# A change to a kernel

A Trainium2 kernel in raw Bass. Each change is traced through the code before it is run; then its result is given, and at the end why.

## The inputs

The reference program's inputs, by name, type and shape:

~~~text
x: float32 [64, 32, 256]
cond_2048: float32 [64, 256]
L0_cond_ada_w: float32 [256, 1536]
L0_cond_ada_b: float32 [1536]
L0_cond_qkv_w: float32 [256, 6144]
L0_cond_qkv_b: float32 [6144]
L0_cond_out_w: float32 [2048, 256]
L0_cond_out_b: float32 [256]
L0_cond_ffn_w1: float32 [256, 1024]
L0_cond_ffn_b1: float32 [1024]
L0_cond_ffn_w2: float32 [1024, 256]
L0_cond_ffn_b2: float32 [256]
L1_cond_W_ih: float32 [256, 768]
L1_cond_W_hh: float32 [256, 768]
L1_cond_b_ih: float32 [768]
L1_cond_b_hh: float32 [768]
L2_cond_rms_weight: float32 [256]
L2_cond_Wk: float32 [256, 256]
L2_cond_Wo: float32 [256, 256]
L2_cond_ln_gamma: float32 [256]
L2_cond_ln_beta: float32 [256]
L3_cond_coupling: float32 [256, 256]
L3_cond_bias: float32 [256]
~~~

## The kernel

This version passes the check below. Parts that the changes do not touch are left out, as marked.

~~~python
import numpy as np
import concourse.bass as bass
from concourse import mybir
F32 = mybir.dt.float32
F32R = mybir.dt.float32r
BF16 = mybir.dt.bfloat16
ACT = mybir.ActivationFunctionType
ALU = mybir.AluOpType
AX = mybir.AxisListType
P = 128
B, T, D = 64, 32, 256
KC = D // P
TOK = B * T
NG = 4
GT = TOK // NG
GB = B // NG
NT = GT // P
BT = P // T
HEADS, DH = 16, 128
NU = 4
HU = HEADS // NU
INNER = HEADS * DH
MLP = 4 * D
MC = MLP // P
NBLK, BLK = 8, T // 8
# ... lines 26 to 32 stand in the diff
                  ("b_hh", 6), ("rms_w", 2), ("ln_gamma", 2), ("ln_beta", 2), ("l3_bias", 2)):
    VEC[_name] = _at
    _at += _n
NVEC = _at
# ... lines 37 to 45 stand in the diff
          "Z3", "w3", "R", "B3", "M3", "e4", "q4",
          "Z4", "S3", "w4", "B4", "S4", "p_raw", "q_raw", "q", "p", "e1")
RK_POOL = ("Ea", "Eb", "h_row", "R1", "R1t", "d_row", "S1", "S1b", "g_row", "S2")
POOL_DVE = ("score_vec", "wo_sum", "wqr", "keys0", "keys1", "wo_mean", "wo_c", "rms_inv", "score", "score_max", "score_sub",
            "sum", "recip", "att_mul0", "att_sum0", "att0", "att_mul1", "att_sum1", "att1")
RK_START = 3
def at(step, events, name):
    return step * len(events) + events.index(name) + 1
def build(nc, xT, cond, ada_w, qkv_w, out_w, ffn_w1, ffn_w2, w_ih, w_hh, wk, wo, coup, vecs, out):
# ... lines 55 to 63 left out
    def row(at_, *tiles):
        made = []
        for name, shape, dtype in tiles:
            t, at_ = place(name, shape, dtype, at_)
            made.append(t)
        return (*made, at_)
    with ctx:
        x_all, ada, vec, cnd, ones, eps_t, gb, idle, perm = row(
# ... lines 72 to 75 left out
        (wo_hi, wo_lo, stage, xc, sq, rs, x_hi, x_lo, qk, V, Pr, BD, o_hi, o_lo, mx, sm, a_end) = row(
            a_w, ("wo_hi", [P, HEADS, D], F32R), ("wo_lo", [P, HEADS, D], F32R), ("stage", [P, 3, HU * DH], F32),
            ("xc", [P, KC, GT], F32), ("sq", [P, KC, GT], F32), ("rs", [P, GT], F32),
            ("x_hi", [P, KC, GT], F32R), ("x_lo", [P, KC, GT], F32R),
            ("qk", [P, 2, 2, GT], F32), ("V", [P, NT, HU * DH], F32), ("Pr", [P, NT * HU, T], F32),
            ("BD", [P, NT * HU, P], F32), ("o_hi", [P, 2, GT], F32R), ("o_lo", [P, 2, GT], F32R),
# ... lines 82 to 84 left out
        (f1_raw, f2_raw, f1_hi, f1_lo, f2_hi, f2_lo, m_hi, m_lo, g_hi, g_lo, f_w) = row(
            perm, ("f1_raw", [P, KC, MLP], F32), ("f2_raw", [P, MC, D], F32),
            ("f1_hi", [P, KC, MLP], F32R), ("f1_lo", [P, KC, MLP], F32R),
            ("f2_hi", [P, MC, D], F32R), ("f2_lo", [P, MC, D], F32R),
            ("m_hi", [P, KC, GT], F32R), ("m_lo", [P, KC, GT], F32R),
            ("g_hi", [P, MC, GT], F32R), ("g_lo", [P, MC, GT], F32R))
        assert f_w <= a_w
        (xtb, xtb_end) = row(a_w, ("xtb", [P, KC, T + 1, B], F32))
        (xorig, fc, fsq, frs, gel, ysc, ih_raw, hh, ih_hi, ih_lo, wk_sb, wo_sb, cp, blk, blk_part, f_end) = row(
            xtb_end, ("xorig", [P, KC, TOK], F32), ("fc", [P, KC, GT], F32),
            ("fsq", [P, KC, GT], F32), ("frs", [P, GT], F32), ("gel", [P, 2, GT], F32), ("ysc", [P, GT], F32),
            ("ih_raw", [P, KC, 3 * D], F32), ("hh", [P, KC, 3 * D], F32),
# ... lines 97 to 106 stand in the diff
            ("wqr", [P, KC, P], F32), ("s_rs", [P, NBLK * B], F32), ("s_sc", [P, NBLK, B], F32),
            ("s_at", [P, NBLK, B], F32), ("s_mx", [P, 2, B], F32), ("s_wb", [P, NBLK, B], F32),
            ("att", [P, KC, B], F32), ("wo_c", [P, KC, D], F32), ("wo_m", [P, KC], F32))
        assert g_end <= a_w and l_end <= a_w
        RKN = ("q", "th", "qsq", "w", "Bk", "Z", "e_a", "e_b", "e_c", "e_d", "M", "Ea", "Eb", "R1", "R",
               "R1t", "S1", "S1b", "S2", "S3", "S4", "pr", "p", "third", "g_row", "h_row", "d_row", "qraw", "q2", "q3", "q4")
        rk = {}
        off = xtb_end
        for n in RKN:
            rk[n], off = place("rk_" + n, [P, KC, B], F32, off)
        assert off <= xtb_end + 16 * KB
        ps = ctx.enter_context(nc.psum_tensor("ps", [P, 8, 512], F32))
        PJ = (0, 1)
        SB = 2
# ... lines 121 to 126 stand in the diff
        ld_x, ld_x0, ld_v, ld_ada = sem("ld_x"), sem("ld_x0"), sem("ld_v"), sem("ld_ada")
        ld_w = [sem(f"ld_w{i}") for i in range(2)]
        ld_ffn = [sem(f"ld_ffn{i}") for i in range(2)]
        ld_stage, ld_late = sem("ld_stage"), sem("ld_late")
        consts, ada_mm, ada_dn, w_hi0, w_rdy, pool_w, wo_rdy = (sem(n) for n in (
            "consts", "ada_mm", "ada_dn", "w_hi0", "w_rdy", "pool_w", "wo_rdy"))
        ln_pe, ln_dve, ln_act, ln_pool, x1_hi, x1_lo = (sem(n) for n in (
            "ln_pe", "ln_dve", "ln_act", "ln_pool", "x1_hi", "x1_lo"))
        proj_done, act_evac, dve_evac, scores_done, soft, exp_done = (sem(n) for n in (
            "proj_done", "act_evac", "dve_evac", "scores_done", "soft", "exp_done"))
        pv_done, ohi_done, olo_done, out_done, gate_done = (sem(n) for n in (
            "pv_done", "ohi_done", "olo_done", "out_done", "gate_done"))
        l2_pe, l2_dve, l2_act, l2_pool, m_hi_s, m_lo_s, fw_hi, fw_lo = (sem(n) for n in (
# ... lines 140 to 151 stand in the diff
            return vec[:, VEC[name] + i:VEC[name] + i + 1]
        def ada_rows(which, g, c=None):
            lo = 2 * which
            bs = bass.ds(g * GB, GB) if not isinstance(g, int) else slice(g * GB, g * GB + GB)
            if c is not None:
                return ada[:, lo + c, bs].unsqueeze(2).to_broadcast([P, GB, T])
            return ada[:, lo:lo + 2, bs].unsqueeze(3).to_broadcast([P, KC, GB, T])
        def group(tile, g, c=None):
            ts = bass.ds(g * GT, GT) if not isinstance(g, int) else slice(g * GT, g * GT + GT)
            return tile[:, :, ts] if c is None else tile[:, c, ts]
        def by_batch(ap):
            return ap.rearrange("p (b t) -> p b t", t=T)
        def quarter(tile, j, c=None):
            rows = tile[:, :, 8 * j:8 * j + 8, :]
# ... lines 166 to 175 stand in the diff
        block = ctx.enter_context(nc.Block())
        @block.sync
        def _(sp):
            sp.dma_start(vec[:, :], vecs).then_inc(ld_v, 16)
            sp.dma_start(cnd[:, :, :], cond).then_inc(ld_v, 16)
            sp.dma_start(x_all[:, :, 0:GT], xT[:, :, 0:GT]).then_inc(ld_x0, 16)
            sp.dma_start(ada_sb[:, :, :], ada_w).then_inc(ld_ada, 16)
            sp.dma_start(BD[:, 0:12, :].rearrange("p a b -> p (a b)"), qkv_w[0, :, 0, :]).then_inc(ld_w[0], 16)
            sp.dma_start(stage[:, :, :].rearrange("p a b -> p (a b)"), qkv_w[0, :, 1, :]).then_inc(ld_w[1], 16)
            sp.dma_start(x_all[:, :, GT:TOK], xT[:, :, GT:TOK]).then_inc(ld_x, 16)
# ... lines 186 to 199 left out
            sp.wait_ge(proj_done, 12 * NU * NG)
            sp.dma_start(f1_raw[:, :, :], ffn_w1).then_inc(ld_ffn[0], 16)
            sp.dma_start(f2_raw[:, :, :], ffn_w2).then_inc(ld_ffn[1], 16)
            sp.wait_ge(gate_done, 1 + len(GATE) * NG)
            sp.wait_ge(out_done, 1 + HEADS * NG)
            sp.dma_start(xorig[:, :, :], xT).then_inc(ld_late, 16)
            sp.dma_start(ih_raw[:, :, :], w_ih).then_inc(ld_late, 16)
            sp.dma_start(hh[:, :, :], w_hh).then_inc(ld_late, 16)
# ... lines 208 to 210 left out
            for i in range(4):
                sp.wait_ge(rk_out, 1 + 8 * (i + 1))
                sp.dma_start(out[:, :, 8 * i:8 * i + 8, :], xtb[:, :, 8 * i:8 * i + 8, :]).then_inc(stored, 16)
            sp.wait_ge(stored, 64)
        @block.tensor
        def _(pe):
            start_counts(pe, "pe")
            def three(out_, pairs, first=True, last=True):
                n = 3 * len(pairs)
                i = 0
                for lh, ll, rh, rl in pairs:
                    for lhsT, rhs in ((lh, rh), (ll, rh), (lh, rl)):
                        r = pe.matmul(out_, lhsT, rhs, start=first and i == 0, stop=last and i == n - 1)
                        i += 1
                return r
# ... lines 226 to 239 left out
            def proj(n, ng, u, piece):
                kind, i = piece
                p = {"q": 2 * i, "k": 2 * i + 1, "v": 8 + i}[kind]
                if p == 0:
                    if u == 0:
                        pe.wait_ge(x1_lo, ng + 1)
# ... lines 246 to 251 left out
                if kind == "v":
                    ts = slice(i * P, i * P + P)
# ... lines 254 to 281 left out
            def head_sum(U, u, h, g):
                pe.wait_ge(olo_done, 1 + 4 * U + h + 1)
                if h == 0:
                    pe.wait_ge(pool_w, 6 * (u + 1) if u < 3 else 20)
                    if u == 0:
                        pe.wait_ge(gate_done, 1 + len(GATE) * g)
# ... lines 288 to 292 left out
                r.then_inc(out_done, 1)
# ... lines 294 to 308 left out
            def run(order, U, u, g, project):
                n = U + 1 if U is not None else 0
                ng = 0 if U is None else g if u < NU - 1 else g + 1
# ... lines 312 to 324 left out
            def l2_mean(g):
                pe.wait_ge(gate_done, 1 + len(GATE) * (g + 1))
                if not isinstance(g, int) or g:
                    pe.wait_ge(l2_act, 2 * g)
                else:
                    pe.wait_ge(ln_act, 2 * NG)
# ... lines 331 to 334 left out
            def attention(g, last):
                for u in range(NU):
                    U = NU * g + u
# ... lines 338 to 349 left out
            def ffn(g, last):
                pe.wait_ge(m_lo_s, g + 1)
                for m in range(MC):
# ... lines 353 to 356 left out
                    pe.wait_ge(gel_done, 1 + 2 * (MC * g + max(m - 1, 0)))
                    ms = slice(m * P, m * P + P)
                    three(ps[:, PJ[m % 2], :], [(f1_hi[:, c, ms], f1_lo[:, c, ms], m_hi[:, c, :], m_lo[:, c, :])
                                                for c in range(KC)]).then_inc(up_done, 1)
                for c in range(KC):
                    pe.wait_ge(fgate, 1 + KC * g)
                    pe.wait_ge(gate_done, 1 + len(GATE) * NG)
                    pe.wait_ge(fw_lo, 2)
                    cs = slice(c * P, c * P + P)
                    for m in range(MC):
                        if c == 0:
                            pe.wait_ge(glo_done, 1 + MC * g + m + 1)
                        r = three(ps[:, YB[c], :], [(f2_hi[:, m, cs], f2_lo[:, m, cs], g_hi[:, m, :], g_lo[:, m, :])],
                                  first=m == 0, last=m == MC - 1)
                    r.then_inc(down_done, 1)
            pe.wait_ge(fw_lo, 1)
            with pe.Fori(0, NG - 1) as g:
                ffn(g, False)
            ffn(NG - 1, True)
# ... lines 376 to 411 stand in the diff
                                  start=k == 0, stop=k == KC - 1)
                r.then_inc(p_keys, 1)
            def mean_mm(j, bank):
                for c in range(KC):
                    r = pe.matmul(ps[:, bank, :], ones[:, :], xtb[:, c, 8 * j:8 * j + 8, :].rearrange("p t b -> p (t b)"),
                                  start=c == 0, stop=c == KC - 1)
                r.then_inc(p_mean, 1)
            pe.wait_ge(blk_done, 3 * NBLK)
# ... lines 420 to 423 left out
            for k in range(KC):
                pe.wait_ge(p_dve, at(0, POOL_DVE, f"keys{k}"))
                r = pe.matmul(ps[:, SB, :], wqr[:, k, :], keys[:, k, :], start=k == 0, stop=k == KC - 1)
            r.then_inc(p_pe, 1)
            for k in range(KC):
                pe.wait_ge(p_act, k + 1)
                r = pe.matmul(ps[:, OB[0], :], ones[:, :], keys2[:, k, :], start=k == 0, stop=k == KC - 1)
            r.then_inc(p_pe, 1)
# ... lines 432 to 434 left out
            pe.wait_ge(p_dve, at(0, POOL_DVE, "att1"))
# ... lines 436 to 439 left out
            r.then_inc(p_pe, 1)
            for j in range(4):
                pe.wait_ge(p_sq, j + 1)
# ... lines 443 to 446 left out
                r.then_inc(p_var, 1)
# ... lines 448 to 458 left out
        def _(act):
# ... lines 460 to 465 left out
            def ln_sqrt(g):
# ... lines 467 to 469 left out
                act.activation(rs[:, :], ps[:, TB, :], ACT.Sqrt, bias=eps_t[:, 0:1]).then_inc(ln_act, 1)
# ... lines 471 to 475 left out
            def query(n, u, h):
# ... lines 477 to 481 left out
                act.activation(qk[:, 0, h % 2, :], ps[:, PJ[0], :], ACT.Identity,
                               bias=col("qkv_b", HU * u + h)).then_inc(act_evac, 1)
            def value(n, i):
                act.wait_ge(proj_done, 12 * n + 8 + i + 1)
                if not (isinstance(n, int) and n == 0):
                    act.wait_ge(pv_done, 1 + 4 * n)
                act.activation(V[:, i, :], ps[:, PJ[0], :], ACT.Copy).then_inc(act_evac, 1)
            def exp(U):
                act.wait_ge(soft, len(SOFT) * U + 2)
                act.activation(Pr[:, :, :], Pr[:, :, :], ACT.Exp, scale=DH ** -0.5).then_inc(exp_done, 1)
            def out_high(U, u, h):
                act.wait_ge(pv_done, 1 + 4 * U + h + 1)
                act.wait_ge(out_done, 1 + 4 * U + max(h - 1, 0))
                act.activation(o_hi[:, h % 2, :], ps[:, OB[h % 2], :], ACT.Identity,
                               bias=col("qkv_b", 2 * HEADS + HU * u + h)).then_inc(ohi_done, 1)
# ... lines 497 to 514 left out
            def l2_sqrt(g):
# ... lines 516 to 518 left out
                act.activation((rs if isinstance(g, int) and g == 0 else frs)[:, :], ps[:, TB, :], ACT.Sqrt, bias=eps_t[:, 0:1]).then_inc(l2_act, 1)
            def m_high(g):
# ... lines 521 to 523 left out
                else:
                    act.wait_ge(proj_done, 12 * NU * NG)
                act.activation(m_hi[:, :, :], (xc if isinstance(g, int) and g == 0 else fc)[:, :, :], ACT.Copy).then_inc(m_hi_s, 1)
            def attention(g, last):
                for u in range(NU):
                    U = NU * g + u
# ... lines 530 to 561 left out
            def ffn(g, last):
                for m in range(MC):
                    act.wait_ge(up_done, MC * g + m + 1)
                    act.wait_ge(glo_done, 1 + MC * g + max(m - 1, 0))
                    act.activation(gel[:, m % 2, :], ps[:, PJ[m % 2], :], ACT.Gelu,
                                   bias=col("ffn_b1", m)).then_inc(gel_done, 1)
                    act.wait_ge(down_done, 1 + KC * g)
                    act.activation(g_hi[:, m, :], ps[:, PJ[m % 2], :], ACT.Gelu,
                                   bias=col("ffn_b1", m)).then_inc(gel_done, 1)
# ... lines 571 to 579 left out
            act.activation(f2_hi[:, :, :], f2_raw[:, :, :], ACT.Copy).then_inc(fw_hi, 1)
            with act.Fori(0, NG - 1) as g:
                ffn(g, False)
            ffn(NG - 1, True)
            act.wait_ge(ld_late, 96)
            act.activation(ih_hi[:, :, :], ih_raw[:, :, :], ACT.Copy).then_inc(iw_hi, 1)
            act.wait_ge(down_done, 1 + KC * NG)
            for c in range(KC):
                act.wait_ge(ffn_out, 1 + 4 * (NG - 1) + 2 * c + 2)
# ... lines 589 to 618 stand in the diff
            act.wait_ge(p_pe, 2)
            act.activation(s_rs[:, :], ps[:, OB[0], :], ACT.Sqrt, bias=eps_t[:, 0:1]).then_inc(p_act, 1)
            act.wait_ge(p_dve, at(0, POOL_DVE, "score_sub"))
            act.activation(s_at[:, :, :], s_at[:, :, :], ACT.Exp).then_inc(p_act, 1)
            def squares(j):
                act.wait_ge(p_y, j + 1)
                act.activation(quarter(yt2, j), quarter(yt, j), ACT.Square).then_inc(p_sq, 1)
            def deviation(j):
                act.wait_ge(p_var, j + 1)
                act.activation(frs4[:, 8 * j:8 * j + 8, :].rearrange("p t b -> p (t b)"), ps[:, VAR_BANK[j], :], ACT.Sqrt,
                               bias=eps_t[:, 0:1]).then_inc(p_dev, 1)
            def affine(j):
                act.wait_ge(*((p_norm, j + 1) if j < 3 else (p_norm3, 1)))
                for c in range(KC):
                    r = act.activation(quarter(yt, j, c), quarter(yt, j, c), ACT.Identity, scale=col("ln_gamma", c),
                                       bias=col("ln_beta", c))
                r.then_inc(p_aff, 1)
# ... lines 636 to 647 left out
            with act.Fori(0, T) as t:
                for k in range(4):
                    qk_ = rk[("q", "q2", "q3", "q4")[k]]
                    if k:
                        act.wait_ge(rk_dve, RK_START + at(t, RK_DVE, ("q2", "q3", "q4")[k - 1]))
                    else:
                        act.wait_ge(rk_dve, RK_START + len(RK_DVE) * t - 2)
                    act.activation(rk["th"][:, :, :], qk_[:, :, :], ACT.Tanh).then_inc(rk_act, 1)
                    act.activation(rk["qsq"][:, :, :], qk_[:, :, :], ACT.Square).then_inc(rk_act, 1)
        @block.vector
        def _(dve):
# ... lines 659 to 662 left out
            def ln_center(g):
# ... lines 664 to 666 left out
                dve.tensor_tensor(xc[:, :, :], group(x_all, g),
                                  ps[:, TB, :].unsqueeze(1).to_broadcast([P, KC, GT]), ALU.subtract).then_inc(ln_dve, 1)
# ... lines 669 to 674 left out
            def key(n, u, h):
# ... lines 676 to 678 left out
                dve.tensor_scalar(qk[:, 1, h % 2, :], ps[:, PJ[1], :], col("qkv_b", HEADS + HU * u + h), None,
                                  ALU.add).then_inc(dve_evac, 1)
            def value(n, i):
                dve.wait_ge(proj_done, 12 * n + 8 + i + 1)
                if not (isinstance(n, int) and n == 0):
                    dve.wait_ge(pv_done, 1 + 4 * n)
                dve.tensor_copy(V[:, i, :], ps[:, PJ[1], :]).then_inc(dve_evac, 1)
            def out_low(U, u, h):
                dve.wait_ge(ohi_done, 4 * U + h + 1)
                dve.scalar_tensor_tensor(o_lo[:, h % 2, :], ps[:, OB[h % 2], :], col("qkv_b", 2 * HEADS + HU * u + h),
                                         o_hi[:, h % 2, :].bitcast(F32), ALU.add, ALU.subtract).then_inc(olo_done, 1)
            def soft_wait(U, name):
                dve.wait_ge(soft, at(U, SOFT, name))
            S = ps[:, SB, :].rearrange("p (a s) -> p a s", s=T)
            whole = [P, NT * HU, T]
            def soft_a(U):
# ... lines 695 to 697 left out
                dve.tensor_tensor(Pr[:, :, :], S, mx[:, :].unsqueeze(2).to_broadcast(whole), ALU.subtract).then_inc(soft, 1)
            def soft_b(U):
# ... lines 700 to 704 left out
                dve.tensor_tensor(Pr[:, :, :], Pr[:, :, :], sm[:, :].unsqueeze(2).to_broadcast(whole), ALU.mult).then_inc(soft, 1)
            def soft_c(U):
                soft_wait(U, "norm")
                dve.wait_ge(pv_done, 1 + 4 * U)
                for j in range(BT):
                    js = slice(j * T, j * T + T)
                    dve.transpose(BD[js, :, js], Pr[js, :, :]).then_inc(soft, 1)
# ... lines 712 to 724 left out
            def gate(g):
                scratch = Pr[:, :, :].rearrange("p a s -> p (a s)")
                dve.wait_ge(out_done, 1 + 16 * g + 16)
                for c in range(KC):
                    if c:
                        dve.wait_ge(gate_done, 1 + at(g, GATE, "add0"))
                    dve.scalar_tensor_tensor(by_batch(scratch), by_batch(ps[:, YB[c], :]), col("out_b", c),
                                             ada_rows(GATE1, g, c), ALU.add, ALU.mult).then_inc(gate_done, 1)
                    dve.wait_ge(gate_done, 1 + at(g, GATE, f"gate{c}"))
                    dve.tensor_tensor(group(x_all, g, c), group(x_all, g, c), scratch, ALU.add).then_inc(gate_done, 1)
# ... lines 735 to 757 left out
            def attention(g, last):
                for u in range(NU):
                    U = NU * g + u
# ... lines 761 to 800 left out
            def ffn(g, last):
                for m in range(MC):
                    dve.wait_ge(gel_done, 1 + 2 * (MC * g + m) + 2)
                    dve.tensor_tensor(g_lo[:, m, :], gel[:, m % 2, :], g_hi[:, m, :].bitcast(F32),
                                      ALU.subtract).then_inc(glo_done, 1)
# ... lines 806 to 811 left out
                for c in range(KC):
                    dve.wait_ge(down_done, 1 + KC * g + c + 1)
                    dve.wait_ge(ffn_out, 1 + 4 * g + 2 * c)
                    dve.scalar_tensor_tensor(by_batch(ysc[:, :]), by_batch(ps[:, YB[c], :]), col("ffn_b2", c),
                                             ada_rows(GATE2, g, c), ALU.add, ALU.mult).then_inc(fgate, 1)
            dve.wait_ge(fw_hi, 2)
            dve.tensor_tensor(f2_lo[:, :, :], f2_raw[:, :, :], f2_hi[:, :, :].bitcast(F32), ALU.subtract).then_inc(fw_lo, 1)
            with dve.Fori(0, NG - 1) as g:
                ffn(g, False)
            ffn(NG - 1, True)
            dve.wait_ge(iw_hi, 1)
            dve.tensor_tensor(ih_lo[:, :, :], ih_raw[:, :, :], ih_hi[:, :, :].bitcast(F32), ALU.subtract).then_inc(iw_lo, 1)
            dve.wait_ge(down_done, 1 + KC * NG)
            dve.wait_ge(glo_done, 1 + MC * NG)
# ... lines 826 to 870 stand in the diff
                dve.wait_ge(p_dve, at(0, POOL_DVE, name))
            def center(j):
                dve.wait_ge(p_mean, j + 1)
                dve.tensor_tensor(quarter(yt, j), quarter(xtb, j),
                                  ps[:, MEAN_BANK[j], :].unsqueeze(1).to_broadcast([P, KC, GT]), ALU.subtract).then_inc(p_cen, 1)
            spread = [P, NBLK, B]
            step("score_vec", dve.tensor_tensor(s_mx[:, 0, 0:KC], vec[:, VEC["rms_w"]:VEC["rms_w"] + KC], cnd[:, :, 1], ALU.mult))
            step("wo_sum", dve.reduce_sum(wo_m[:, :], wo_sb[:, :, :], axis=AX.X))
            done("score_vec")
            step("wqr", dve.tensor_copy(wqr[:, :, :], s_mx[:, 0, 0:KC].unsqueeze(2).to_broadcast([P, KC, P])))
            for c in range(KC):
                dve.wait_ge(p_keys, 2)
                step(f"keys{c}", dve.tensor_copy(keys[:, c, :], ps[:, PJ[c], :]))
            done("wo_sum")
            step("wo_mean", dve.tensor_scalar(wo_m[:, :], wo_m[:, :], 1.0 / D, None, ALU.mult))
            done("wo_mean")
            step("wo_c", dve.tensor_tensor(wo_c[:, :, :], wo_sb[:, :, :], wo_m[:, :].unsqueeze(2).to_broadcast([P, KC, D]),
# ... lines 888 to 890 left out
            dve.wait_ge(p_act, 3)
            step("rms_inv", dve.reciprocal(s_rs[:, :], s_rs[:, :]))
            done("rms_inv")
            dve.wait_ge(p_pe, 1)
# ... lines 895 to 901 left out
            dve.wait_ge(p_act, 4)
# ... lines 903 to 914 left out
            dve.wait_ge(p_pe, 3)
            for j in range(4):
                dve.wait_ge(p_cen, j + 1)
# ... lines 918 to 921 left out
                r.then_inc(p_y, 1)
            def inverse(j):
                f4 = frs4[:, 8 * j:8 * j + 8, :]
                dve.wait_ge(p_dev, j + 1)
                dve.reciprocal(f4, f4).then_inc(p_inv, 1)
            for j in range(4):
                inverse(j)
            dve.wait_ge(p_inv, 4)
            dve.tensor_tensor(quarter(yt, 3), quarter(yt, 3), by_row(frs4, 3), ALU.mult).then_inc(p_norm3, 1)
            dve.tensor_copy(rk["q"][:, :, :], cnd[:, :, :])
            dve.wait_ge(rk_pool, 2)
            dve.tensor_tensor(rk["e_a"][:, :, :], rk["d_row"][:, :, :], cnd[:, :, :], ALU.subtract).then_inc(rk0, 1)
            dve.wait_ge(p_aff, 4)
            dve.tensor_tensor(quarter(xtb, 3), quarter(xtb, 3), quarter(yt, 3), ALU.add).then_inc(rk0, 1)
# ... lines 936 to 938 left out
            with dve.Fori(0, T) as t:
                def mine(name):
                    dve.wait_ge(rk_dve, RK_START + at(t, RK_DVE, name))
                def pool(name):
                    dve.wait_ge(rk_pool, 2 + at(t, RK_POOL, name))
# ... lines 944 to 947 left out
                def inc(r):
                    r.then_inc(rk_dve, 1)
# ... lines 950 to 953 left out
                for k in range(3):
# ... lines 955 to 957 left out
                    else:
                        dve.wait_ge(rk_dve, RK_START + len(RK_DVE) * t)
# ... lines 960 to 997 left out
        def _(pool):
            start_counts(pool, "pool")
            TT, TS = pool.tensor_tensor, pool.tensor_scalar
            def modulate(buf, factors, which_scale, which_shift, g, s_dve, s_pool):
                pool.wait_ge(s_dve, 2 * g + 2)
                TT(buf[:, :, :], buf[:, :, :], factors[:, :].unsqueeze(1).to_broadcast([P, KC, GT]), ALU.mult).then_inc(s_pool, 1)
# ... lines 1004 to 1014 left out
            def split(hi, lo, src):
                nonlocal n
                pool.wait_ge(ld_stage, 16 * (n + 1))
                TS(hi, src, 1.0, 0.0, ALU.mult, ALU.add).then_inc(pool_w, 1)
                pool.wait_ge(pool_w, 2 * n + 1)
                TT(lo, src, hi.bitcast(F32), ALU.subtract).then_inc(pool_w, 1)
# ... lines 1021 to 1029 left out
            with pool.Fori(1, NG) as g:
                modulate(xc, rs, SCALE1, SHIFT1, g, ln_dve, ln_pool)
            def finish(g):
                for c in range(KC):
                    pool.wait_ge(fgate, 1 + KC * g + c + 1)
                    TT(ysc[:, :], ysc[:, :], group(x_all, g, c), ALU.add).then_inc(ffn_out, 1)
                    if c == 0:
                        pool.wait_ge(ld_late, 96)
                    pool.wait_ge(ffn_out, 1 + 4 * g + 2 * c + 1)
                    dst = xtb[:, c, 0:T, bass.ds(g * GB, GB)] if not isinstance(g, int) else xtb[:, c, 0:T, g * GB:g * GB + GB]
                    TT(dst.rearrange("p t b -> p b t"), by_batch(ysc[:, :]), by_batch(group(xorig, g, c)),
                       ALU.add).then_inc(ffn_out, 1)
            modulate(xc, rs, SCALE2, SHIFT2, 0, l2_dve, l2_pool)
            with pool.Fori(0, NG - 1) as g:
                modulate(fc, frs, SCALE2, SHIFT2, g + 1, l2_dve, l2_pool)
# ... lines 1045 to 1084 stand in the diff
                TT(quarter(yt, j), quarter(yt, j), by_row(frs4, j), ALU.mult).then_inc(p_norm, 1)
            def add_in(j):
                pool.wait_ge(p_aff, j + 1)
                TT(quarter(xtb, j), quarter(xtb, j), quarter(yt, j), ALU.add).then_inc(p_add, 1)
            normalise(0)
            normalise(1)
            add_in(0)
            normalise(2)
            pool.memset(rk["third"][:, :, :], 1 / 3)
            r_ = {n: rk[n][:, :, :] for n in rk}
            l3_bias = vec[:, VEC["l3_bias"]:VEC["l3_bias"] + KC].unsqueeze(2).to_broadcast([P, KC, B])
            pool.wait_ge(p_add, 1)
            TT(r_["d_row"], xtb[:, :, 0, :], l3_bias, ALU.add).then_inc(rk_pool, 1)
            pool.wait_ge(rk_pool, 1)
            TS(r_["g_row"], r_["d_row"], A_P * BETA, -A_P * ALPHA, ALU.mult, ALU.add).then_inc(rk_pool, 1)
# ... lines 1100 to 1102 left out
            pool.wait_ge(p_add, 3)
            with pool.Fori(0, T) as t:
                def at_step(tile, i):
                    return tile[:, :, bass.ds(i, 1), :].rearrange("p c t b -> p c (t b)")
                def dve_(name):
                    pool.wait_ge(rk_dve, RK_START + at(t, RK_DVE, name))
                def mine(name):
                    pool.wait_ge(rk_pool, 2 + at(t, RK_POOL, name))
                pool.wait_ge(rk_dve, RK_START + len(RK_DVE) * t)
                pool.wait_ge(rk_pool, 2 + len(RK_POOL) * t)
                TT(r_["Ea"], r_["e_a"], r_["g_row"], ALU.add).then_inc(rk_pool, 1)
                mine("Ea")
                TT(r_["Eb"], r_["Ea"], r_["g_row"], ALU.add).then_inc(rk_pool, 1)
                TS(r_["h_row"], r_["d_row"], 1 - A_P * BETA / 3, A_P * ALPHA / 3, ALU.mult, ALU.add).then_inc(rk_pool, 1)
                dve_("q2")
                TT(r_["R1"], r_["q2"], r_["q"], ALU.subtract).then_inc(rk_pool, 1)
                mine("R1")
                TT(r_["R1t"], r_["R1"], r_["third"], ALU.mult).then_inc(rk_pool, 1)
                TT(r_["d_row"], at_step(xtb, t + 1), l3_bias, ALU.add).then_inc(rk_pool, 1)
                TT(r_["S1"], r_["e_a"], r_["e_b"], ALU.subtract).then_inc(rk_pool, 1)
                dve_("e3")
                mine("S1")
                TT(r_["S1b"], r_["S1"], r_["e_c"], ALU.subtract).then_inc(rk_pool, 1)
                TS(r_["g_row"], r_["d_row"], A_P * BETA, -A_P * ALPHA, ALU.mult, ALU.add).then_inc(rk_pool, 1)
                mine("S1b")
                TT(r_["S2"], r_["S1b"], r_["e_c"], ALU.subtract).then_inc(rk_pool, 1)
                xt = xtb[:, :, bass.ds(t, 1), :].rearrange("p c t b -> p c (t b)")
                dve_("q")
                TT(xt, xt, r_["q"], ALU.add).then_inc(rk_out, 1)
# ... lines 1132 to 1164 left out
~~~

## The check

Each version is built for the chip and then run in the instruction-level simulator with its race detector on. The run must end, and the outputs must be finite and agree with the reference within bounds. A version can fail by a data race, a semaphore race, a deadlock, NaN or inf, wrong values, a read of memory that it has not written, or a refusal by the build. The simulator fills memory that was never written with NaN and refuses most reads of bytes that still belong to an earlier tile.

## Change 1, to the kernel above

~~~diff
--- before.py
+++ after.py
@@ -26,7 +26,7 @@
 DT, EPSILON, ALPHA, BETA, CLAMP = 0.01, 0.08, 0.7, 0.8, 20.0
 LN_EPS = 1e-6
 A_P = EPSILON * DT / 2
-WARM_GRU, WARM_RK = 28, 16
+WARM_RK = 16
 VEC = {}
 _at = 0
 for _name, _n in (("ada_b", 12), ("qkv_b", 48), ("out_b", 2), ("ffn_b1", 8), ("ffn_b2", 2), ("b_ih", 6),
@@ -37,9 +37,11 @@
 SHIFT1, SCALE1, GATE1, SHIFT2, SCALE2, GATE2 = range(6)
 SOFT = ("max", "sub", "sum", "recip", "norm", "tr0", "tr1", "tr2", "tr3")
 GATE = ("gate0", "add0", "gate1", "add1")
-GRU_DVE = ("pre_r", "r_bias", "n_base", "pre_z", "r_hn", "pre_n", "z_h", "zc_n", "h")
-GRU_ACT = ("r", "z", "zc", "n")
-GRU_PE = ("r", "z", "hn")
+GRU_PE = ("r0", "r1", "z0", "hn0", "z1", "hn1")
+GRU_DVE = ("pre_r0", "pre_r1", "pre_z0", "r_hn0", "pre_n0", "z_h0", "pre_z1", "zc_n0", "h0", "r_hn1", "pre_n1", "z_h1",
+           "zc_n1", "h1")
+GRU_ACT = ("r0", "r1", "z0", "zc0", "n0", "z1", "zc1", "n1")
+GI_STEPS = (4, 9, 13, 18, 22, 27, 31, 36)
 RK_ACT = ("tanh", "square")
 RK_DVE = ("Z1", "w1", "B1", "M1", "e2", "q2",
           "Z2", "w2", "B2", "M2", "e3", "q3",
@@ -97,10 +99,10 @@
             ("ih_hi", [P, KC, 3 * D], F32R), ("ih_lo", [P, KC, 3 * D], F32R),
             ("wk_sb", [P, KC, D], F32), ("wo_sb", [P, KC, D], F32), ("cp", [P, KC, D], F32),
             ("blk", [P, KC, NBLK, B], F32), ("blk_part", [P, KC, B], F32))
-        (gi, y_hi, y_lo, ht, ar, az, rg, zg, zcg, ng, rb, nb, zh, rn, pn, zn, bhn, g_end) = row(
+        (gi, y_hi, y_lo, ht, ar, az, rg, zg, zcg, ng, zh, rn, pn, zn, g_end) = row(
             perm, ("gi", [P, 6, T, B], F32), ("y_hi", [P, KC, TOK], F32R), ("y_lo", [P, KC, TOK], F32R),
-            ("ht", [P, KC, B], F32), *[(n, [P, KC, B], F32) for n in (
-                "ar", "az", "rg", "zg", "zcg", "ng", "rb", "nb", "zh", "rn", "pn", "zn", "bhn")])
+            ("ht", [P, 2, KC, B], F32), *[(n, [P, KC, B], F32) for n in (
+                "ar", "az", "rg", "zg", "zcg", "ng", "zh", "rn", "pn", "zn")])
         (yt, yt2, frs4, keys, keys2, wqr, s_rs, s_sc, s_at, s_mx, s_wb, att, wo_c, wo_m, l_end) = row(
             perm, ("yt", [P, KC, T, B], F32), ("yt2", [P, KC, T, B], F32), ("frs4", [P, T, B], F32),
             ("keys", [P, KC, NBLK * B], F32), ("keys2", [P, KC, NBLK * B], F32),
@@ -121,6 +123,7 @@
         OB = (3, 4)
         YB = (5, 6)
         TB = 7
+        R_BANK, Z_BANK, N_BANK = (SB, OB[0]), (OB[1], YB[0]), (YB[1], TB)
         MEAN_BANK, VAR_BANK = (*YB, *PJ), (OB[0], SB, *YB)
         def sem(name):
             return ctx.enter_context(nc.semaphore(name))
@@ -140,12 +143,12 @@
             "l2_pe", "l2_dve", "l2_act", "l2_pool", "m_hi_s", "m_lo_s", "fw_hi", "fw_lo"))
         up_done, gel_done, glo_done, down_done, fgate, ffn_out = (sem(n) for n in (
             "up_done", "gel_done", "glo_done", "down_done", "fgate", "ffn_out"))
-        iw_hi, iw_lo, y0_hi, y_split, gi_mm, gi_act = (sem(n) for n in (
-            "iw_hi", "iw_lo", "y0_hi", "y_split", "gi_mm", "gi_act"))
+        iw_hi, iw_lo, y0_hi, y0_lo, y_split, gi_mm, gi_act = (sem(n) for n in (
+            "iw_hi", "iw_lo", "y0_hi", "y0_lo", "y_split", "gi_mm", "gi_act"))
         h0, gru_pe, gru_act, gru_dve, gru_out = (sem(n) for n in ("h0", "gru_pe", "gru_act", "gru_dve", "gru_out"))
-        p_pe, p_dve, p_act, p_keys, p_mean, p_cen, p_y, p_sq, p_var, p_dev, p_inv, p_norm, p_norm3, p_aff, p_add, blk_done, blk_turn = (
+        p_pe, p_dve, p_act, p_keys, p_mean, p_cen, p_y, p_sq, p_var, p_dev, p_inv, p_norm, p_norm3, p_aff, p_add, blk_done = (
             sem(n) for n in ("p_pe", "p_dve", "p_act", "p_keys", "p_mean", "p_cen", "p_y", "p_sq", "p_var", "p_dev", "p_inv",
-                             "p_norm", "p_norm3", "p_aff", "p_add", "blk_done", "blk_turn"))
+                             "p_norm", "p_norm3", "p_aff", "p_add", "blk_done"))
         rk_pe, rk_act, rk_dve, rk_pool, rk_out, rk0, stored = (sem(n) for n in (
             "rk_pe", "rk_act", "rk_dve", "rk_pool", "rk_out", "rk0", "stored"))
         def col(name, i):
@@ -166,10 +169,10 @@
             return rows.rearrange("p c t b -> p c (t b)") if c is None else rows[:, c].rearrange("p t b -> p (t b)")
         def by_row(tile, j):
             return tile[:, 8 * j:8 * j + 8, :].rearrange("p t b -> p (t b)").unsqueeze(1).to_broadcast([P, KC, GT])
-        counts_from_one = {"pe": (pv_done, out_done, down_done, gi_mm),
-                           "act": (gel_done, gi_act),
-                           "dve": (olo_done, gate_done, glo_done, fgate, gru_dve, rk_dve),
-                           "pool": (ffn_out, gru_out, rk_out)}
+        counts_from_one = {"pe": (pv_done, out_done, down_done),
+                           "act": (gel_done,),
+                           "dve": (olo_done, gate_done, glo_done, fgate, rk_dve),
+                           "pool": (ffn_out, rk_out)}
         def start_counts(engine, name):
             for s in counts_from_one[name]:
                 engine.sem_inc(s, RK_START if s is rk_dve else 1)
@@ -376,36 +379,43 @@
             def keep_warm(n):
                 for _ in range(n):
                     pe.matmul(ps[:, TB, 0:P], idle[:, :], idle[:, :], start=True, stop=True)
-            def input_gates(j, m):
-                if m == 0:
-                    pe.wait_ge(y_split, 2 * j + 2)
-                pe.wait_ge(gi_act, 1 + 6 * j + max(m - 1, 0))
-                ms = slice(m * P, m * P + P)
-                js = slice(0, GT) if isinstance(j, int) and j == 0 else bass.ds(GT * j, GT)
-                three(ps[:, PJ[m % 2], :], [(ih_hi[:, c, ms], ih_lo[:, c, ms], y_hi[:, c, js], y_lo[:, c, js])
-                                            for c in range(KC)]).then_inc(gi_mm, 1)
-            def recur(t, j, s_, last):
-                pe.wait_ge(gru_dve, 1 + len(GRU_DVE) * t)
-                for part, bank in ((0, SB), (1, OB[0]), (2, OB[1])):
-                    for c in range(KC):
-                        ms = slice((KC * part + c) * P, (KC * part + c) * P + P)
-                        for k in range(KC):
-                            r = pe.matmul(ps[:, bank, c * B:c * B + B], hh[:, k, ms], ht[:, k, :],
-                                          start=k == 0, stop=k == KC - 1)
-                    r.then_inc(gru_pe, 1)
-                if not last and s_ >= 2:
-                    input_gates(j + 1, s_ - 2)
-                else:
-                    keep_warm(WARM_GRU)
+            def input_gates(j, lo, hi):
+                for i in range(lo, hi):
+                    m, c, term = i // 6, i % 6 // 3, i % 3
+                    if i == 0:
+                        pe.wait_ge(y0_lo if j == 0 else y_split, max(2 * j, 2))
+                    if i % 6 == 0 and 6 * j + m > 1:
+                        pe.wait_ge(gi_act, 6 * j + m - 1)
+                    ms, js = slice(m * P, m * P + P), slice(GT * j, GT * j + GT)
+                    r = pe.matmul(ps[:, PJ[m % 2], :], (ih_hi if term != 1 else ih_lo)[:, c, ms],
+                                  (y_hi if term != 2 else y_lo)[:, c, js], start=i % 6 == 0, stop=i % 6 == 5)
+                    if i % 6 == 5:
+                        r.then_inc(gi_mm, 1)
+            def state_tile(t, part, c, k, bank):
+                ms = slice((KC * part + c) * P, (KC * part + c) * P + P)
+                return pe.matmul(ps[:, bank[c], 0:B], hh[:, k, ms], ht[:, t % 2, k, :], start=k == 0, stop=k == KC - 1)
+            def recur(t):
+                if t:
+                    pe.wait_ge(gru_dve, at(t - 1, GRU_DVE, "h0"))
+                for c in range(KC):
+                    state_tile(t, 0, c, 0, R_BANK)
+                if t:
+                    pe.wait_ge(gru_dve, at(t - 1, GRU_DVE, "h1"))
+                for c in range(KC):
+                    state_tile(t, 0, c, 1, R_BANK).then_inc(gru_pe, 1)
+                for c in range(KC):
+                    state_tile(t, 1, c, 0, Z_BANK)
+                    state_tile(t, 1, c, 1, Z_BANK).then_inc(gru_pe, 1)
+                    state_tile(t, 2, c, 0, N_BANK)
+                    state_tile(t, 2, c, 1, N_BANK).then_inc(gru_pe, 1)
+                j, s_ = t // 8, t % 8
+                if j < NG - 1:
+                    input_gates(j + 1, GI_STEPS[s_ - 1] if s_ else 0, GI_STEPS[s_])
             pe.wait_ge(iw_lo, 1)
-            for m in range(6):
-                input_gates(0, m)
+            input_gates(0, 0, 36)
             pe.wait_ge(h0, 1)
-            with pe.Fori(0, NG - 1) as j:
-                for s_ in range(8):
-                    recur(8 * j + s_, j, s_, False)
-            for s_ in range(8):
-                recur(8 * (NG - 1) + s_, NG - 1, s_, True)
+            for t in range(T):
+                recur(t)
             def keys_mm(c):
                 for k in range(KC):
                     r = pe.matmul(ps[:, PJ[c], :], wk_sb[:, k, c * P:c * P + P], blk[:, k, :, :].rearrange("p n b -> p (n b)"),
@@ -589,30 +599,30 @@
                 act.activation(y_hi[:, c, 0:GT], quarter(xtb, 0, c), ACT.Copy).then_inc(y0_hi, 1)
             act.wait_ge(h0, 1)
             def gates_out(j, m):
-                act.wait_ge(gi_mm, 1 + 6 * j + m + 1)
-                ts = slice(0, 8) if isinstance(j, int) and j == 0 else bass.ds(8 * j, 8)
-                act.activation(gi[:, m, ts, :].rearrange("p t b -> p (t b)"), ps[:, PJ[m % 2], :],
+                act.wait_ge(gi_mm, 6 * j + m + 1)
+                act.activation(gi[:, m, 8 * j:8 * j + 8, :].rearrange("p t b -> p (t b)"), ps[:, PJ[m % 2], :],
                                ACT.Identity, bias=gb[:, m:m + 1]).then_inc(gi_act, 1)
             for m in range(6):
                 gates_out(0, m)
-            def recur(t, j, s_, last):
+            def recur(t):
                 def wait_dve(name):
-                    act.wait_ge(gru_dve, 1 + at(t, GRU_DVE, name))
-                wait_dve("pre_r")
-                act.activation(rg[:, :, :], ar[:, :, :], ACT.Sigmoid).then_inc(gru_act, 1)
-                wait_dve("pre_z")
-                act.activation(zg[:, :, :], az[:, :, :], ACT.Sigmoid).then_inc(gru_act, 1)
-                act.activation(zcg[:, :, :], az[:, :, :], ACT.Sigmoid, scale=-1.0).then_inc(gru_act, 1)
-                wait_dve("pre_n")
-                act.activation(ng[:, :, :], pn[:, :, :], ACT.Tanh).then_inc(gru_act, 1)
-                if not last and s_ >= 2:
-                    gates_out(j + 1, s_ - 2)
+                    act.wait_ge(gru_dve, at(t, GRU_DVE, name))
+                for c in range(KC):
+                    wait_dve(f"pre_r{c}")
+                    act.activation(rg[:, c, :], ar[:, c, :], ACT.Sigmoid).then_inc(gru_act, 1)
+                for c in range(KC):
+                    wait_dve(f"pre_z{c}")
+                    act.activation(zg[:, c, :], az[:, c, :], ACT.Sigmoid).then_inc(gru_act, 1)
+                    act.activation(zcg[:, c, :], az[:, c, :], ACT.Sigmoid, scale=-1.0).then_inc(gru_act, 1)
+                    wait_dve(f"pre_n{c}")
+                    act.activation(ng[:, c, :], pn[:, c, :], ACT.Tanh).then_inc(gru_act, 1)
+                j, s_ = t // 8, t % 8
+                if j < NG - 1:
+                    for m in range((GI_STEPS[s_ - 1] if s_ else 0) // 6, GI_STEPS[s_] // 6):
+                        gates_out(j + 1, m)
             act.activation(gb[:, 6:7], gb[:, 0:1], ACT.Sigmoid)
-            with act.Fori(0, NG - 1) as j:
-                for s_ in range(8):
-                    recur(8 * j + s_, j, s_, False)
-            for s_ in range(8):
-                recur(8 * (NG - 1) + s_, NG - 1, s_, True)
+            for t in range(T):
+                recur(t)
             for k in range(KC):
                 act.wait_ge(p_dve, at(0, POOL_DVE, f"keys{k}"))
                 act.activation(keys2[:, k, :], keys[:, k, :], ACT.Square).then_inc(p_act, 1)
@@ -826,45 +836,69 @@
             for c in range(KC):
                 dve.wait_ge(y0_hi, c + 1)
                 r = dve.tensor_tensor(y_lo[:, c, 0:GT], quarter(xtb, 0, c), y_hi[:, c, 0:GT].bitcast(F32), ALU.subtract)
-                r.then_inc(y_split, 1)
+                r.then_inc(y0_lo, 1)
             dve.tensor_copy(gb[:, 4:6], vec[:, VEC["b_ih"] + 4:VEC["b_ih"] + 6])
             dve.tensor_tensor(gb[:, 0:4], vec[:, VEC["b_ih"]:VEC["b_ih"] + 4], vec[:, VEC["b_hh"]:VEC["b_hh"] + 4], ALU.add)
-            dve.tensor_copy(bhn[:, :, :], vec[:, VEC["b_hh"] + 4:VEC["b_hh"] + 6].unsqueeze(2).to_broadcast([P, KC, B]))
-            dve.tensor_copy(ht[:, :, :], cnd[:, :, :]).then_inc(h0, 1)
+            dve.tensor_copy(ht[:, 0, :, :], cnd[:, :, :]).then_inc(h0, 1)
             dve.wait_ge(h0, 1)
             def recur(t):
-                def half(bank):
-                    return ps[:, bank, 0:KC * B].rearrange("p (c b) -> p c b", b=B)
-                def gates(part):
-                    return gi[:, KC * part:KC * part + KC, bass.ds(t, 1), :].rearrange("p c t b -> p c (t b)")
+                old, new = ht[:, t % 2, :, :], ht[:, (t + 1) % 2, :, :]
+                def pe_(name):
+                    dve.wait_ge(gru_pe, at(t, GRU_PE, name))
+                def act_(name):
+                    dve.wait_ge(gru_act, at(t, GRU_ACT, name))
                 def mine(name):
-                    dve.wait_ge(gru_dve, 1 + at(t, GRU_DVE, name))
-                dve.wait_ge(gru_pe, at(t, GRU_PE, "r"))
-                dve.tensor_tensor(ar[:, :, :], half(SB), gates(0), ALU.add).then_inc(gru_dve, 1)
-                dve.wait_ge(gru_act, at(t, GRU_ACT, "r"))
-                dve.tensor_tensor(rb[:, :, :], rg[:, :, :], bhn[:, :, :], ALU.mult).then_inc(gru_dve, 1)
-                mine("r_bias")
-                dve.tensor_tensor(nb[:, :, :], rb[:, :, :], gates(2), ALU.add).then_inc(gru_dve, 1)
-                dve.wait_ge(gru_pe, at(t, GRU_PE, "z"))
-                dve.tensor_tensor(az[:, :, :], half(OB[0]), gates(1), ALU.add).then_inc(gru_dve, 1)
-                dve.wait_ge(gru_pe, at(t, GRU_PE, "hn"))
-                dve.tensor_tensor(rn[:, :, :], half(OB[1]), rg[:, :, :], ALU.mult).then_inc(gru_dve, 1)
-                mine("r_hn")
-                dve.tensor_tensor(pn[:, :, :], rn[:, :, :], nb[:, :, :], ALU.add).then_inc(gru_dve, 1)
-                dve.wait_ge(gru_act, at(t, GRU_ACT, "z"))
-                dve.tensor_tensor(zh[:, :, :], zg[:, :, :], ht[:, :, :], ALU.mult).then_inc(gru_dve, 1)
-                dve.wait_ge(gru_act, at(t, GRU_ACT, "n"))
-                dve.tensor_tensor(zn[:, :, :], ng[:, :, :], zcg[:, :, :], ALU.mult).then_inc(gru_dve, 1)
-                dve.wait_ge(gru_out, 1 + t)
-                mine("zc_n")
-                dve.tensor_tensor(ht[:, :, :], zn[:, :, :], zh[:, :, :], ALU.add).then_inc(gru_dve, 1)
-            with dve.Fori(0, T // 8) as j:
-                dve.wait_ge(gi_act, 1 + 6 * (j + 1))
-                for s_ in range(8):
-                    recur(8 * j + s_)
-            dve.wait_ge(gru_out, 1 + T)
+                    dve.wait_ge(gru_dve, at(t, GRU_DVE, name))
+                def gate(part, c):
+                    return gi[:, KC * part + c, t, :]
+                def pre_r(c):
+                    pe_(f"r{c}")
+                    dve.tensor_tensor(ar[:, c, :], ps[:, R_BANK[c], 0:B], gate(0, c), ALU.add).then_inc(gru_dve, 1)
+                def pre_z(c):
+                    pe_(f"z{c}")
+                    dve.tensor_tensor(az[:, c, :], ps[:, Z_BANK[c], 0:B], gate(1, c), ALU.add).then_inc(gru_dve, 1)
+                def r_hn(c):
+                    pe_(f"hn{c}")
+                    act_(f"r{c}")
+                    dve.scalar_tensor_tensor(rn[:, c, :], ps[:, N_BANK[c], 0:B], col("b_hh", 4 + c), rg[:, c, :],
+                                             ALU.add, ALU.mult).then_inc(gru_dve, 1)
+                def pre_n(c):
+                    mine(f"r_hn{c}")
+                    dve.tensor_tensor(pn[:, c, :], rn[:, c, :], gate(2, c), ALU.add).then_inc(gru_dve, 1)
+                def z_h(c):
+                    act_(f"z{c}")
+                    dve.tensor_tensor(zh[:, c, :], zg[:, c, :], old[:, c, :], ALU.mult).then_inc(gru_dve, 1)
+                def zc_n(c):
+                    act_(f"n{c}")
+                    dve.tensor_tensor(zn[:, c, :], ng[:, c, :], zcg[:, c, :], ALU.mult).then_inc(gru_dve, 1)
+                def state(c):
+                    if t > 1:
+                        dve.wait_ge(gru_out, t - 1)
+                    mine(f"zc_n{c}")
+                    dve.tensor_tensor(new[:, c, :], zn[:, c, :], zh[:, c, :], ALU.add).then_inc(gru_dve, 1)
+                if t % 8 == 0:
+                    dve.wait_ge(gi_act, 6 * (t // 8) + 2)
+                pre_r(0)
+                pre_r(1)
+                if t % 8 == 0:
+                    dve.wait_ge(gi_act, 6 * (t // 8) + 6)
+                pre_z(0)
+                r_hn(0)
+                pre_n(0)
+                z_h(0)
+                pre_z(1)
+                zc_n(0)
+                state(0)
+                r_hn(1)
+                pre_n(1)
+                z_h(1)
+                zc_n(1)
+                state(1)
+            for t in range(T):
+                recur(t)
+            dve.wait_ge(gru_out, T)
             dve.wait_ge(blk_done, 3 * NBLK)
-            dve.wait_ge(gru_dve, 1 + len(GRU_DVE) * T)
+            dve.wait_ge(gru_dve, len(GRU_DVE) * T)
             def step(name, r):
                 r.then_inc(p_dve, 1)
             def done(name):
@@ -1045,40 +1079,32 @@
                 finish(g)
             finish(NG - 1)
             def split_inputs(j):
-                t8, at8 = (slice(0, 8), slice(0, GT)) if isinstance(j, int) else (bass.ds(8 * j, 8), bass.ds(GT * j, GT))
+                t8, at8 = slice(8 * j, 8 * j + 8), slice(GT * j, GT * j + GT)
                 for c in range(KC):
                     r = pool.tensor_copy(y_hi[:, c, at8], xtb[:, c, t8, :].rearrange("p t b -> p (t b)"))
                 r.then_inc(y_split, 1)
-                pool.wait_ge(y_split, 2 * j + 1)
+                pool.wait_ge(y_split, 2 * j - 1)
                 TT(y_lo[:, :, at8], xtb[:, :, t8, :].rearrange("p c t b -> p c (t b)"), y_hi[:, :, at8].bitcast(F32),
                    ALU.subtract).then_inc(y_split, 1)
-            def keep_state(j, s_):
-                t = 8 * j + s_
-                def row_(i):
-                    return xtb[:, :, i, :] if isinstance(i, int) else xtb[:, :, bass.ds(i, 1), :].rearrange("p c t b -> p c (t b)")
-                pool.wait_ge(gru_dve, 1 + len(GRU_DVE) * t + len(GRU_DVE))
-                TT(row_(t), row_(t), ht[:, :, :], ALU.add).then_inc(gru_out, 1)
-                i, n = s_ % BLK, (8 // BLK) * j + s_ // BLK
+            def keep_state(t):
+                row_ = xtb[:, :, t, :]
+                pool.wait_ge(gru_dve, at(t, GRU_DVE, "h1"))
+                TT(row_, row_, ht[:, (t + 1) % 2, :, :], ALU.add).then_inc(gru_out, 1)
+                n, i = t // BLK, t % BLK
                 if i:
-                    pool.wait_ge(gru_out, 1 + t + 1)
+                    pool.wait_ge(gru_out, t + 1)
                     if i > 1:
                         pool.wait_ge(blk_done, (BLK - 1) * n + i - 1)
-                    pool.sem_inc(blk_turn, 1)
-                if i == 1:
-                    TT(blk_part[:, :, :], row_(t), row_(t - 1), ALU.add).then_inc(blk_done, 1)
-                elif i:
-                    to = blk_part[:, :, :] if i < BLK - 1 else blk[:, :, n, :] if isinstance(n, int) else \
-                        blk[:, :, bass.ds(n, 1), :].rearrange("p c n b -> p c (n b)")
-                    TT(to, blk_part[:, :, :], row_(t), ALU.add).then_inc(blk_done, 1)
+                    so_far = xtb[:, :, t - 1, :] if i == 1 else blk_part[:, :, :]
+                    to = blk_part[:, :, :] if i < BLK - 1 else blk[:, :, n, :]
+                    TT(to, so_far, row_, ALU.add).then_inc(blk_done, 1)
             pool.wait_ge(ffn_out, 1 + 4 * NG)
             pool.wait_ge(down_done, 1 + KC * NG)
-            with pool.Fori(0, NG - 1) as j:
-                for s_ in range(8):
-                    keep_state(j, s_)
-                    if s_ == 0:
-                        split_inputs(j + 1)
-            for s_ in range(8):
-                keep_state(NG - 1, s_)
+            split_inputs(1)
+            for t in range(T):
+                keep_state(t)
+                if t in (0, 8):
+                    split_inputs(t // 8 + 2)
             pool.memset(xtb[:, :, T, :], 0.0)
             def normalise(j):
                 pool.wait_ge(p_inv, j + 1)
~~~

### Trace

1. Hunks in order.
 - Constants: `WARM_GRU` goes. `GRU_PE` has 6 names, `GRU_DVE` 14, `GRU_ACT` 8. `GI_STEPS` is new.
 - Layout: `ht` becomes `[P, 2, KC, B]`; `rb`, `nb`, `bhn` go.
 - Banks: `R_BANK` = (2,3), `Z_BANK` = (4,5), `N_BANK` = (6,7).
 - Semaphores: `y0_lo` is added and `blk_turn` removed. `gi_mm`, `gi_act`, `gru_dve`, `gru_out` now count from 0.
 - PE: `input_gates` is cut into matmul ranges, `recur` is split per chunk, loops are unrolled.
 - ACT: per-chunk gates, `gates_out` by completed gate.
 - DVE: per-chunk recurrence, double-buffered state.
 - Pool: `split_inputs(1)` moves ahead of the steps, the others follow t = 0 and 8; `keep_state` is unrolled.

2. Do counts match names? PE increments r0, r1 (the k=1 tiles), then z0, hn0, z1, hn1: `GRU_PE`. ACT emits r0, r1, z0, zc0, n0, z1, zc1, n1: `GRU_ACT`. DVE calls pre_r 0,1, pre_z0, r_hn0, pre_n0, z_h0, pre_z1, zc_n0, state0, r_hn1, pre_n1, z_h1, zc_n1, state1: `GRU_DVE`. For t=0 h0 is 9 and h1 is 14; t=1 ends at 28; t=31 ends at 448, which equals `len(GRU_DVE) * T`. Each of these semaphores has one incrementing engine in the printed lines.

3. Can the engines block one another within a step? At t=0 PE runs all state tiles without a `gru_dve` wait. DVE's pre_r0 needs r0. `r_hn(0)` needs hn0 and ACT r0, and ACT r0 needs only pre_r0. `z_h(0)` needs z0, which needs pre_z0, issued earlier. `zc_n(0)` needs n0, which needs pre_n0 (5), while pre_z1 (7) is issued before DVE stops there. ACT then takes z1. No cycle appears.

4. PE at t=1: `pe.wait_ge(gru_dve, at(t - 1, GRU_DVE, "h0"))` is 9, then k=0 tiles go to banks 2 and 3. Are those banks still read? pre_r0 and pre_r1 are counts 1 and 2, so both reads are finished. Banks 4 to 7 are written only after 14, which covers pre_z1 and r_hn1. While DVE runs r_hn1 on bank 7, PE can only be in 2, 3 or the PJ banks. The Trainium skill makes same bank and quadrant across engines the hazard; none coincides here.

5. Accumulation: bank 2 opens with k=0, bank 3 opens, then each gets k=1. The Trainium skill confines the clear of a first matmul to its own 2 KiB bank, so bank 3's start leaves bank 2's partial sum alone. An input-gate group stays open over steps in bank 0 or 1, which no state tile touches.

6. Input gates for j=1. Step 0 does i=0..3. Step 1 does 4..8, finishing gate 0 and opening gate 1. Step 2 opens gate 2 at i=12, needing `gi_act` >= 6+2-1 = 7. Who gives 7? ACT after step 1: `GI_STEPS[1] // 6` is 1, so `gates_out(1, 0)` runs, waiting `gi_mm` >= 7, met in PE's step 1. Gate 3 (step 4) needs 8, given after step 2; gate 4 (step 5) needs 9, given after step 3; gate 5 (step 6) needs 10, given after step 5, since 27//6 = 4. Step 7 finishes gate 5 and ACT evacuates it. All are available without a cycle. For j=0, m=2 waits 1, served by ACT's initial `gates_out` loop, which needs only h0 from DVE. Gates 0 and 1 there skip the wait, but `y0_lo` >= 2 follows `y0_hi`, issued by ACT after its last Gelu reads of those banks.

7. Does DVE read `gi` too soon? At t=8 it waits 8 for m=0,1 and 12 before the rest; pre_r reads m=0,1, later calls m=2..5. At t=0 these are 2 and 6. The indices `KC * part + c` agree. The last block has all 24.

8. `y_split`: `split_inputs(1)` makes 1, waits 2*1-1 = 1, makes 2; PE wants 2. For j=2 it is 3, 4; for j=3, 5, 6, wanted at t=16 and made after `keep_state(8)`. The increment rides on the second copy; each Q7 core takes its own share in order, so the completion covers both copies on the same partitions.

9. The moved `split_inputs(1)` may overwrite live FFN bytes. From `perm`, `y_hi` is 49152..65536 and `y_lo` 65536..81920; `m_hi` begins at 49152, `g_hi` is 57344..73728, `g_lo` 73728..90112. Pool first passes `pool.wait_ge(down_done, 1 + KC * NG)` = 9, the final down matmul. That PE chain waited on every `glo_done` and, before the up projections, on `m_lo_s`. No reader or writer remains. Its source rows 8..15 are covered by the `ffn_out` wait, and `keep_state` rewrites them only later, from t=8, behind Pool's own `gru_out` waits of the steps before.

10. State buffers. At t, `new` is `ht[(t+1)%2]`, last read by PE and DVE at t-1 and by Pool in `keep_state(t-2)`. `gru_out` >= t-1 is exactly that Pool add: t=2 waits 1, t=31 waits 30. PE's t-1 reads precede r0 of t, which DVE waited for. t=0 reads slot 0, written with `h0`; slot 1 is written by state(0) and state(1) before PE or Pool reads it.

11. Same-engine reuse: `mine` covers rn before pn and zn before state; zh lies earlier in the same count. Is `old` visible to z_h? PE waited h1 of t-1 before z0, and pre_z waited z0. `rg`, `zg`, `ng` rewritten by ACT follow a pre_* count of the new step, beyond the old readers. `ar`, `az`, `pn` rewritten by DVE follow n1 of t-1.

12. New operands: `r_hn` has one PSUM tensor, one SBUF tensor and a `[P,1]` scalar from `col("b_hh", 4 + c)`; b_hh has 6 columns, so 4 and 5 are in range. (hn + b)·r + gi_n equals the old sum, and `gb` columns 4 and 5 hold only b_ih, so the bias is not added twice. Pool never touches PSUM.

13. Entering the new banks at t=0: banks 5 and 6 were last read by DVE's fgate operations, ahead of the `h0` copy on DVE's queue. Bank 7's readers were ACT's sqrt and the DVE centring of the LN stages. The `m_lo_s` path printed for PE puts those before the last group's FFN, and PE then waits `h0`. On exit PE waits `blk_done` 24, Pool's last block add after `gru_out` 32, so banks are free for keys and means.

14. `keep_state`: BLK is 4; t=1 sums rows 0 and 1, t=2 waits `blk_done` 1, t=3 waits 2 and writes `blk[0]`; t=31 waits 23 and makes 24. The removed `blk_turn` has no waiter in the printed code, and both waits before the sum stay.

15. Space: `ht` plus scratch falls from 7168 to 6144 bytes, ending at 88064 past `perm`, inside the old extent. Left-out lines that might use the re-based semaphores are not shown, and nothing rests on them.

16. Weighing: no fault was reached. The riskiest new access is PE's early k=0 write into banks 2 and 3 from a half-updated state, closed by the h0 wait (chunk 0 written, both pre_r reads done) and the h1 wait before k=1. Next is the early `split_inputs(1)`, closed by `down_done` 9. The version is expected to pass.

Verdict before the run: it passes the check (chance of passing: 88 in 100).

### Result

The version passed the check. It also gave the right result on a Trainium2 chip.

## Why change 1 passed

A near version failed with a semaphore race:

~~~text
SemaphoreRace: PE (I-2426) waits for semaphore $151 y_split >= 2, which can be met by DVE (I-5145) (incremented it to 1), Pool (I-6621) (incremented it to 2) and also by DVE (I-5145) (incremented it to 1), DVE (I-5147) (incremented it to 3): on hardware the wait may pass after either.
~~~

From that version to this one:

~~~diff
--- before.py
+++ after.py
@@ -144,6 +144,6 @@
         up_done, gel_done, glo_done, down_done, fgate, ffn_out = (sem(n) for n in (
             "up_done", "gel_done", "glo_done", "down_done", "fgate", "ffn_out"))
-        iw_hi, iw_lo, y0_hi, y_split, gi_mm, gi_act = (sem(n) for n in (
-            "iw_hi", "iw_lo", "y0_hi", "y_split", "gi_mm", "gi_act"))
+        iw_hi, iw_lo, y0_hi, y0_lo, y_split, gi_mm, gi_act = (sem(n) for n in (
+            "iw_hi", "iw_lo", "y0_hi", "y0_lo", "y_split", "gi_mm", "gi_act"))
         h0, gru_pe, gru_act, gru_dve, gru_out = (sem(n) for n in ("h0", "gru_pe", "gru_act", "gru_dve", "gru_out"))
         p_pe, p_dve, p_act, p_keys, p_mean, p_cen, p_y, p_sq, p_var, p_dev, p_inv, p_norm, p_norm3, p_aff, p_add, blk_done = (
@@ -384,5 +384,5 @@
                     m, c, term = i // 6, i % 6 // 3, i % 3
                     if i == 0:
-                        pe.wait_ge(y_split, 2 * j + 2)
+                        pe.wait_ge(y0_lo if j == 0 else y_split, max(2 * j, 2))
                     if i % 6 == 0 and 6 * j + m > 1:
                         pe.wait_ge(gi_act, 6 * j + m - 1)
@@ -837,5 +837,5 @@
                 dve.wait_ge(y0_hi, c + 1)
                 r = dve.tensor_tensor(y_lo[:, c, 0:GT], quarter(xtb, 0, c), y_hi[:, c, 0:GT].bitcast(F32), ALU.subtract)
-                r.then_inc(y_split, 1)
+                r.then_inc(y0_lo, 1)
             dve.tensor_copy(gb[:, 4:6], vec[:, VEC["b_ih"] + 4:VEC["b_ih"] + 6])
             dve.tensor_tensor(gb[:, 0:4], vec[:, VEC["b_ih"]:VEC["b_ih"] + 4], vec[:, VEC["b_hh"]:VEC["b_hh"] + 4], ALU.add)
@@ -1084,5 +1084,5 @@
                     r = pool.tensor_copy(y_hi[:, c, at8], xtb[:, c, t8, :].rearrange("p t b -> p (t b)"))
                 r.then_inc(y_split, 1)
-                pool.wait_ge(y_split, 2 * j + 1)
+                pool.wait_ge(y_split, 2 * j - 1)
                 TT(y_lo[:, :, at8], xtb[:, :, t8, :].rearrange("p c t b -> p c (t b)"), y_hi[:, :, at8].bitcast(F32),
                    ALU.subtract).then_inc(y_split, 1)
~~~

The easiest place to break was the handover of the split inputs to PE. Change 1 puts `split_inputs(1)` before the step loop, where Pool has waited only for `ffn_out` and `down_done`. Nothing there orders Pool after DVE's two `y_lo` subtractions for block 0.

In the passing kernel, DVE and Pool shared `y_split`, but `split_inputs(j + 1)` came after `keep_state(j, 0)`. Its `gru_dve` wait is met only after DVE's first step, which needs `gru_pe`, and PE gets there only after waiting for `y_split` at 2.

The near version moved Pool early and kept one semaphore. Its message shows PE's wait for 2 met by one DVE increment plus one from Pool, the second DVE increment then making 3. Likely, on hardware, PE could then use the second chunk of `y_lo` before it was written; the near version was not run on a chip.

What holds it here is `r.then_inc(y0_lo, 1)` with `pe.wait_ge(y0_lo if j == 0 else y_split, max(2 * j, 2))`. Block 0 waits for two increments of DVE alone; blocks 1 to 3 wait for 2, 4 and 6 of Pool alone. Pool's own wait becomes `2 * j - 1`: 1, 3, 5. On `y_split`, where every increment is 1, an increment that a wait does not count must be ordered after that wait or after the increments it counts; in the near version, DVE's second increment was ordered after neither.

The trace in hindsight. Step 8 comes nearest to the decisive place: it counts Pool's 1 and 2, 3 and 4, 5 and 6 against PE's waits, and those recount correctly. But it does not ask why `y0_lo` exists or say that DVE no longer adds to `y_split`. Step 2's remark about one incrementing engine covers `gru_pe`, `gru_act` and `gru_dve` only. Step 6 uses `y0_lo` >= 2 for the bank reuse, not for this race, so the real risk was closed only in part. Step 13 leans on left-out LN lines for bank 7; the pass settles that doubt for the simulator, and the chip run gave the right result.

To carry over. When work that increments a shared semaphore is moved earlier, check which wait used to keep it behind the other engine's increments; where every increment is 1, if a wait counts those increments but not the moved work's, and nothing orders the moved work after those increments or after that wait, the wait is ambiguous: one cure is to restore such an order, another to give each engine its own semaphore with its thresholds recounted, as with `y0_lo` and `y_split`.
